# A change to a kernel

A Trainium2 kernel in raw Bass. Each change is traced through the code before it is run; then its result is given, and at the end why.

## The inputs

From the reference program:

~~~python
kernel_name = 'mk_metaformer_d2_conv_nchw128_0a6681'
~~~

The reference program's inputs, by name, type and shape:

~~~text
x: float32 [2, 128, 64, 64]
L0_conv_b1_offw: float32 [2, 128, 1, 1]
L0_conv_b1_offb: float32 [2]
L0_conv_b1_modw: float32 [1, 128, 1, 1]
L0_conv_b1_modb: float32 [1]
L0_conv_b1_regw: float32 [256, 128, 1, 1]
L0_conv_b1_gng: float32 [256]
L0_conv_b1_gnb: float32 [256]
L0_conv_b2_offw: float32 [2, 128, 1, 1]
L0_conv_b2_offb: float32 [2]
L0_conv_b2_modw: float32 [1, 128, 1, 1]
L0_conv_b2_modb: float32 [1]
L0_conv_b2_regw: float32 [256, 128, 1, 1]
L0_conv_b2_gng: float32 [256]
L0_conv_b2_gnb: float32 [256]
L0_conv_b3_offw: float32 [18, 128, 3, 3]
L0_conv_b3_offb: float32 [18]
L0_conv_b3_modw: float32 [9, 128, 3, 3]
L0_conv_b3_modb: float32 [9]
L0_conv_b3_regw: float32 [256, 128, 3, 3]
L0_conv_b3_gng: float32 [256]
L0_conv_b3_gnb: float32 [256]
L0_conv_b4_offw: float32 [98, 128, 7, 7]
L0_conv_b4_offb: float32 [98]
L0_conv_b4_modw: float32 [49, 128, 7, 7]
L0_conv_b4_modb: float32 [49]
L0_conv_b4_regw: float32 [256, 128, 7, 7]
L0_conv_b4_gng: float32 [256]
L0_conv_b4_gnb: float32 [256]
L0_conv_pool_w: float32 [256, 128, 1, 1]
L0_conv_pool_gng: float32 [256]
L0_conv_pool_gnb: float32 [256]
L0_conv_fuse_w: float32 [128, 1280, 1, 1]
L0_conv_fuse_gng: float32 [128]
L0_conv_fuse_gnb: float32 [128]
L0_ffn_router_w: float32 [128, 8]
L0_ffn_router_b: float32 [8]
L0_ffn_expert_w: float32 [8, 128, 128]
L0_ffn_expert_b: float32 [8, 128]
L1_conv_in_proj_w: float32 [512, 128]
L1_conv_dwconv_w: float32 [512, 1, 5, 5]
L1_conv_conv1d_w: float32 [256, 1, 4]
L1_conv_conv1d_b: float32 [256]
L1_conv_x_proj_w: float32 [40, 256]
L1_conv_dt_proj_w: float32 [256, 8]
L1_conv_dt_proj_b: float32 [256]
L1_conv_A_log: float32 [256, 16]
L1_conv_D: float32 [256]
L1_conv_out_proj_w: float32 [128, 256]
L1_conv_ca_fc1_w: float32 [16, 256]
L1_conv_ca_fc2_w: float32 [256, 16]
L1_conv_sa_conv_w: float32 [1, 2, 7]
L1_ffn_gate_w: float32 [64, 128]
L1_ffn_gate_b: float32 [64]
L1_ffn_weight1: float32 [64, 129, 512]
L1_ffn_weight2: float32 [64, 513, 128]
~~~

## The kernel

This version passes the check below. Parts that the changes do not touch are left out, as marked.

~~~python
from contextlib import ExitStack
import numpy as np
import concourse.bass as bass
from concourse import mybir
ALU = mybir.AluOpType
ACT = mybir.ActivationFunctionType
F32 = mybir.dt.float32
I32 = mybir.dt.int32
AX_X = mybir.AxisListType.X
P = 128
B = 2
H = W = 64
# ... lines 13 to 17 left out
GROUPS = TILES // TPG
# ... lines 19 to 22 left out
BRANCHES = [("b4", 7), ("b3", 3), ("b1", 1), ("b2", 1)]
TAPS_OF = [k * k for _, k in BRANCHES]
TAPS = sum(TAPS_OF)
FIRST_TAP = [sum(TAPS_OF[:i]) for i in range(len(BRANCHES))]
# ... lines 27 to 70 left out
def table_writer(sp, tables, t):
# ... lines 72 to 84 left out
    def image(b, part, index):
        count = TILES // B // TABLE_PARTS
        r, v, h = index // 4, index // 2 % 2, index % 2
# ... lines 88 to 103 left out
    for tap in work[part * share:(part + 1) * share]:
# ... lines 105 to 149 left out
def image_norm(nc, ident, d, tables, t, fu):
# ... lines 151 to 155 left out
    with ExitStack() as ctx:
# ... lines 157 to 178 left out
        def _(sp):
# ... lines 180 to 193 left out
            for part in range(TABLE_PARTS):
                sp.wait_ge(normed, (part + 1) * (GPB // TABLE_PARTS))
                for index in range(8):
                    image(0, part, index)
# ... lines 198 to 227 left out
        def _(dve):
# ... lines 229 to 231 left out
            for g in range(GROUPS):
# ... lines 233 to 240 left out
                dve.sem_inc(moments, 1)
# ... lines 242 to 249 left out
                dve.sem_inc(normed, 1)
# ... lines 251 to 295 left out
SLOTS_IN = len(BRANCHES) + 1
COLS_GN = SLOTS_IN * HALVES
TERMS = len(BRANCHES) * HALVES
# ... lines 299 to 317 left out
def deformable(nc, d, ident, tables, t, fu, xp_dram, y_dram, stats_sb, mean_sb):
# ... lines 319 to 337 left out
    LAST_TAP = [t0 + taps - 1 for t0, taps in zip(FIRST_TAP, TAPS_OF)]
    VT = TPG // 2
    AT = TPG - VT
    LAG = 2
    BEHIND = 1
    ROWS = SPAN // W
    with ExitStack() as ctx:
# ... lines 345 to 351 left out
        index_sb = sb("index", [P, 2, TAPS, TPG], I32)
# ... lines 353 to 404 left out
        acc_free = sem("acc_free")
        y_counted = sem("y_counted")
        y_free = sem("y_free")
        stored = [sem(f"stored{br}") for br in range(len(BRANCHES))]
# ... lines 409 to 419 left out
        def group_loop(eng, unit, after=lambda g, ring, tap: None):
# ... lines 421 to 435 left out
        def _(sp):
            _, image = table_writer(sp, tables, t)
            def load_strip(b, gl):
                row = slice(gl * ROWS, gl * ROWS + STRIP_ROWS) if isinstance(gl, int) else bass.ds(gl * ROWS, STRIP_ROWS)
                sp.dma_start(strip[:], xp_dram[:, b, row, :]).then_inc(strip_loaded, 16)
            def load_tap(g, tap, pair):
                sp.wait_ge(multiplied, g * TAPS + tap + 3)
                at = slice(tap, tap + 1) if isinstance(tap, int) else bass.ds(tap, 1)
                sp.dma_start(tapw[pair][:].unsqueeze(1), d["tap_w"][:, at, :]).then_inc(tap_loaded[pair], 16)
            def store(b, gl, br):
                at = slice(gl * SPAN, (gl + 1) * SPAN) if isinstance(gl, int) else bass.ds(gl * SPAN, SPAN)
                sp.wait_ge(acc_free, (b * GPB + gl) * len(BRANCHES) + br + 4)
                for h in range(HALVES):
                    sp.dma_start(y_dram[br][b, h, :, at], y_sb[br][:, h, :]).then_inc(stored[br], 16)
            def settle(b, gl, br):
                sp.wait_ge(stored[br], (b * GPB + gl + 1) * (16 * HALVES))
                sp.sem_inc(y_free, 1)
# ... lines 453 to 460 left out
            def serve(b, gl, nb, ngl):
                g = b * GPB + gl
                first = LAG if g > 0 else LAG + 6 * SLOTS
                for tap in range(LAG, first):
                    load_tap(g, tap, tap % 2)
                    at = tap - LAG - 2
# ... lines 467 to 478 left out
                for rounds in (LOOPS[LAG] if g > 0 else 0, LOOPS[LAG + SLOTS * LOOPS[LAG]]) if g < LOOPED else ():
# ... lines 480 to 485 left out
                for tap in range(tap, TAPS):
                    load_tap(g, tap, tap % 2)
                    hidden(g, tap)
                    if tap == LAST_TAP[0] + 5:
# ... lines 490 to 492 left out
                for tap in range(LAG):
                    load_tap(g + 1, tap, tap % 2)
                    hidden(g + 1, tap)
                for br in range(1, len(BRANCHES)):
                    store(b, gl, br)
                for br in range(1, len(BRANCHES)):
                    settle(b, gl, br)
            for tap in range(LAG):
# ... lines 501 to 505 left out
            sp.sem_inc(y_free, 2 * len(BRANCHES))
# ... lines 507 to 511 left out
        def _(pool):
            def unit(g, ring, use, tap, slot, pair):
                n = g * TAPS + tap
                if g == GPB and isinstance(tap, int) and tap == 0:
# ... lines 516 to 518 left out
                pool.sem_inc(fetch, 1)
# ... lines 520 to 526 left out
        def _(dve):
# ... lines 528 to 533 left out
            def unit(g, ring, use, tap, slot, pair):
                n = g * TAPS + tap
                if isinstance(tap, int) and tap == 0:
# ... lines 537 to 540 left out
                if not isinstance(tap, int) or tap + 2 < TAPS:
                    deal(ring, tap + 2, (slot + 2) % SLOTS)
                elif g + 1 < GROUPS:
# ... lines 544 to 547 left out
                if not isinstance(tap, int) or tap + SLOTS < TAPS:
                    list_rows(ring, tap + SLOTS, slot)
                elif g + 1 < GROUPS:
# ... lines 551 to 562 left out
                nc.vector.tensor_tensor(sampled[pair][:], left, part_ps[:, :, 1, :], ALU.add).then_inc(summed, 1)
# ... lines 564 to 571 left out
            def count(g, br):
                done = g * len(BRANCHES) + br
                dve.wait_ge(acc_free, done + 4)
                for h in range(HALVES):
                    nc.vector.bn_stats(stats_sb[:, br, h, bass.ds((g + 1) * 6, 6)],
                                       y_sb[br][:, h, :]).then_inc(y_counted, 1)
# ... lines 578 to 612 left out
            def factors(c):
# ... lines 614 to 625 left out
                dve.sem_inc(raw_free, 1)
            def weights(c, ring):
# ... lines 628 to 634 left out
                dve.sem_inc(weight_ready, 1)
# ... lines 636 to 653 left out
            def hidden(at):
                v = nc.vector
                f, k = fusing(at, 8)
                if at == 1:
                    dve.wait_ge(y_counted, 1 + 2 * HALVES * (len(BRANCHES) - 1) + GPB * len(BRANCHES) * HALVES)
# ... lines 659 to 665 left out
                    dve.sem_inc(spread, 1)
                elif at == 4:
# ... lines 668 to 673 left out
                elif at == 7:
                    dve.wait_ge(meant, 3)
                    v.tensor_tensor(gmv[:, :, 1], gmv[:, :, 1], aside_ps[:, 0:COLS_GN], ALU.add).then_inc(spread, 1)
                elif at == 9:
# ... lines 678 to 685 left out
                elif k == 0:
# ... lines 687 to 689 left out
                elif at == FUSED_AT:
                    dve.wait_ge(fused_counted, GPB)
                    v.bn_aggr(mvf[:], stats_f[:]).then_inc(spread, 1)
                elif at == FUSED_AT + 2:
# ... lines 694 to 699 left out
                elif at == FUSED_AT + 5:
                    dve.wait_ge(meant, 6)
                    v.tensor_tensor(gmf[:, 1:2], gmf[:, 1:2], aside_ps[:, 0:1], ALU.add).then_inc(spread, 1)
                elif at == FUSED_AT + 8:
# ... lines 704 to 723 left out
            dve.sem_inc(summed, SLOTS)
# ... lines 725 to 728 left out
            for tap in range(2):
                deal(0, tap, tap)
            dve.sem_inc(y_counted, 1 + HALVES * (len(BRANCHES) - 1))
            for b in range(B):
                nc.vector.tensor_reduce(total[:, b:b + 1], fu.xpad[:, b, HALO:HALO + H, HALO:HALO + W],
                                        mybir.AxisListType.XY, ALU.add).then_inc(reduced, 1)
            dve.wait_ge(reduced, B)
            nc.vector.tensor_scalar(mean_sb[:], total[:], 1.0 / L, None, ALU.mult).then_inc(averaged, 1)
            group_loop(dve, unit, after)
            for late in range(1, len(BRANCHES)):
                count(GROUPS - 1, late)
            dve.wait_ge(y_counted, HALVES * ((GROUPS + 2) * len(BRANCHES) - 2) + 1)
        @block.tensor
        def _(pe):
            pe.sem_inc(turned, 2)
            pe.sem_inc(multiplied, 4)
            def turn(g, tap, pair):
                n = g * TAPS + tap
                pe.wait_ge(operand, n + 1)
                pe.wait_ge(summed, n + SLOTS + 1)
                for j in range(TPG):
                    t = nc.tensor.transpose(turn_ps[:, j * TILE:(j + 1) * TILE], sampled[pair][:, j, :],
                                            ident[:])
                t.then_inc(turned, 1)
            def multiply(g, tap, pair, use, first=False, last=False, br=0):
                n = g * TAPS + tap
                pe.wait_ge(tap_loaded[pair], (use + 1) * 16)
                pe.wait_ge(operand, n + 2)
                if first:
                    pe.wait_ge(acc_free, g * len(BRANCHES) + br + 3)
                for h in range(HALVES):
                    m = nc.tensor.matmul(acc_ps[:, h, :], tapw[pair][:, h * P:(h + 1) * P],
                                         turned_sb[pair][:], start=first, stop=last, skip_group_check=not (first or last))
                m.then_inc(multiplied, 1)
            def known(g, tap):
                br = max(i for i, t0 in enumerate(FIRST_TAP) if t0 <= tap)
                multiply(g, tap, tap % 2, g * (TAPS // 2) + tap // 2, tap == FIRST_TAP[br], tap == LAST_TAP[br], br)
            pe.wait_ge(cleared, CLEARS)
            def hidden(at):
                f, k = fusing(at, 1)
                if at == 0:
                    pe.wait_ge(sorted_out, GROUPS * TPG * SORTS)
                    pe.wait_ge(fu.loaded, 16 * fu.LOADS)
                    pe.wait_ge(averaged, 1)
                    for h in range(HALVES):
                        m = nc.tensor.matmul(aside_ps[:, h:h + 1], fu.pool_w[:, h * P:(h + 1) * P], mean_sb[:, 0:1],
                                             start=True, stop=True)
                    m.then_inc(meant, 1)
                elif at == 3:
                    pe.wait_ge(spread, 1)
                    nc.tensor.matmul(aside_ps[:, 0:2 * COLS_GN], fu.average[:], mvs[:].rearrange("p c k -> p (c k)"),
                                     start=True, stop=True).then_inc(meant, 1)
                elif at == 6:
                    pe.wait_ge(spread, 2)
                    nc.tensor.matmul(aside_ps[:, 0:COLS_GN], fu.average[:], apart[:],
                                     start=True, stop=True).then_inc(meant, 1)
                elif at == 11:
                    pe.wait_ge(rooted, 1 + HALVES)
                    for h in range(HALVES):
                        m = nc.tensor.matmul(aside_ps[:, 0:1], fu.fuse_w[:, TERMS + h, :], pooled[:, h:h + 1],
                                             start=(h == 0), stop=(h == HALVES - 1))
                    m.then_inc(meant, 1)
                elif k is not None and k < TERMS // 2:
                    pe.wait_ge(term_active, f * TERMS + 2 * k + 2)
                    if k == 0:
                        pe.wait_ge(rooted, 4)
                        if f > 0:
                            pe.wait_ge(fused_done, f)
                    for i in (2 * k, 2 * k + 1):
                        m = nc.tensor.matmul(aside_ps[:], fu.fuse_w[:, i, :], fu.terms[i], start=i == 0,
                                             stop=i == TERMS - 1, skip_group_check=0 < i < TERMS - 1)
                    m.then_inc(terms_summed, 1)
                elif at == FUSED_AT + 1:
                    pe.wait_ge(spread, 5)
                    nc.tensor.matmul(aside_ps[:, 0:2], fu.average_f[:], mvf[:], start=True, stop=True)\
                        .then_inc(meant, 1)
                elif at == FUSED_AT + 4:
                    pe.wait_ge(spread, 6)
                    nc.tensor.matmul(aside_ps[:, 0:1], fu.average_f[:], apart[:, 0:1], start=True, stop=True)\
                        .then_inc(meant, 1)
# ... lines 809 to 814 stand in the diff
                        if c == 1:
                            begin = LAG + 1
# ... lines 817 to 829 stand in the diff
            act.wait_ge(cleared, CLEARS)
            def stage(c, half, shifts=range(KMAX)):
                row = half * (STRIP_ROWS - HALF_ROWS)
                if c == 1:
                    shift_rows(nc, t, fu.xpad[:, 0, ROWS + row:ROWS + row + HALF_ROWS, :], shifts)
                    return
                if shifts[0] == 0:
                    act.wait_ge(strip_loaded, 16 * (c - 1))
                shift_rows(nc, t, strip[:, row:row + HALF_ROWS, :], shifts)
                if half == 1 and shifts[-1] == KMAX - 1:
                    act.wait_ge(t.patched, 2 * KMAX * (c + 1))
                    act.sem_inc(strip_free, 1)
            def weigh(g, use, tap, slot):
                act.wait_ge(dealt, g * TAPS + tap + 1)
                act.wait_ge(gathered[slot], (use + 1) * (16 * TPG))
                for v in range(4):
                    if v == 2:
                        act.wait_ge(summed, g * TAPS + tap + SLOTS)
                    for j in range(VT, TPG):
                        src = corners[slot][:, j, v, :]
                        dst = src if v < 2 else part_ps[:, j, v - 2, :]
                        nc.scalar.activation(dst, src, ACT.Copy,
                                             scale=share[slot][:, j - VT, v:v + 1]).then_inc(weighed_a, 1)
            def operands(g, tap, pair):
                n = g * TAPS + tap
                act.wait_ge(multiplied, n + 3)
                act.wait_ge(turned, n + 3)
                nc.scalar.activation(turned_sb[pair][:], turn_ps[:], ACT.Copy).then_inc(operand, 1)
            def copy_out(g, br):
                done = g * len(BRANCHES) + br
                if done < 0:
                    act.sem_inc(acc_free, 1)
                    return
                if done == 0:
                    act.wait_ge(t.written[1], 16 * TABLE_PUTS)
                act.wait_ge(multiplied, g * TAPS + LAST_TAP[br] + 5)
                act.wait_ge(y_free, done + 1 + len(BRANCHES))
                act.wait_ge(y_counted, counted_before(g, br))
# ... lines 868 to 889 stand in the diff
                    act.wait_ge(spread, 3)
                    nc.scalar.activation(std[:], gmv[:, :, 1], ACT.Sqrt, bias=eps_sb[:]).then_inc(rooted, 1)
                elif at == 10:
                    act.wait_ge(spread, 4)
                    for h in range(HALVES):
                        c = TERMS + h
                        nc.scalar.activation(pooled[:, h:h + 1], mvs[:, c, 0:1], ACT.Relu, bias=shift[:, c:c + 1],
                                             scale=scale[:, c:c + 1]).then_inc(rooted, 1)
                elif at == 13:
                    act.wait_ge(meant, 4)
                    nc.scalar.activation(pooled_part[:], aside_ps[:, 0:1], ACT.Copy).then_inc(rooted, 1)
                elif k is not None and k < TERMS // 2:
                    if k == 0:
                        act.wait_ge(rooted, 4)
                    act.wait_ge(terms_loaded[k], (f + 1) * 32)
                    for i in (2 * k, 2 * k + 1):
                        nc.scalar.activation(fu.terms[i], fu.terms[i], ACT.Relu, bias=shift[:, i:i + 1],
                                             scale=scale[:, i:i + 1]).then_inc(term_active, 1)
                elif k == TERMS // 2 + 2:
                    act.wait_ge(terms_summed, (f + 1) * (TERMS // 2))
                    nc.scalar.activation(fu.norm0[:, f * SPAN:(f + 1) * SPAN], aside_ps[:], ACT.Identity,
                                         bias=pooled_part[:]).then_inc(fused_done, 1)
                elif at == FUSED_AT + 7:
                    act.wait_ge(spread, 7)
                    nc.scalar.activation(std[:, 0:1], gmf[:, 1:2], ACT.Sqrt, bias=eps_sb[:]).then_inc(rooted, 1)
            def after(g, ring, tap):
                if g >= LOOPED:
                    hidden(since(g, tap))
                for half, c in ((1, g + 1), (0, g + 2)):
                    if c < GROUPS and tap == SORT_AT[half]:
                        sort(nc, act, t, c, half)
                if g == 0 and tap == 1:
                    sort(nc, act, t, 1, 0)
                    stage(1, 1)
                if g + 2 >= GROUPS:
                    return
                if tap == STAGE_AT[0]:
                    stage(g + 2, 0)
                shift = 2 * (tap - STAGE_AT[1])
                if 0 <= shift < KMAX:
# ... lines 930 to 937 stand in the diff
        eps_sb = sb("eps", [P, 1])
        gmean = sb("gmean", [P, cols])
        gvar = sb("gvar", [P, cols])
        apart = sb("apart", [P, cols])
        std = sb("std", [P, cols])
        rstd = sb("rstd", [P, cols])
        ps = [pb(f"ps{i}", [P, 512]) for i in range(3)]
        averaged = sem("averaged")
        steps = sem("steps")
        rooted = sem("rooted")
        squared = sem("squared")
        spread = sem("spread")
        block = ctx.enter_context(nc.Block())
        @block.tensor
        def _(pe):
            nc.tensor.matmul(ps[0][:, 0:cols], average[:], mean[:], start=True, stop=True).then_inc(averaged, 1)
            nc.tensor.matmul(ps[1][:, 0:cols], average[:], var[:], start=True, stop=True).then_inc(averaged, 1)
            pe.wait_ge(squared, 1)
            nc.tensor.matmul(ps[2][:, 0:cols], average[:], apart[:], start=True, stop=True).then_inc(averaged, 1)
        @block.scalar
        def _(act):
            act.wait_ge(spread, 1)
            nc.scalar.activation(std[:], gvar[:], ACT.Sqrt, bias=eps_sb[:]).then_inc(rooted, 1)
        @block.vector
        def _(dve):
            own = Tally(dve, steps)
            own.done(nc.vector.memset(eps_sb[:], eps))
            dve.wait_ge(averaged, 2)
            own.done(nc.vector.tensor_copy(gmean[:], ps[0][:, 0:cols]))
            own.settle()
            own.done(nc.vector.tensor_tensor(apart[:], mean[:], gmean[:], ALU.subtract))
            own.settle()
            nc.vector.tensor_tensor(apart[:], apart[:], apart[:], ALU.mult).then_inc(squared, 1)
            own.done(nc.vector.tensor_copy(gvar[:], ps[1][:, 0:cols]))
            own.settle()
            dve.wait_ge(averaged, 3)
            nc.vector.tensor_tensor(gvar[:], gvar[:], ps[2][:, 0:cols], ALU.add).then_inc(spread, 1)
            dve.wait_ge(rooted, 1)
            own.done(nc.vector.reciprocal(rstd[:], std[:]))
            own.settle()
            own.done(nc.vector.tensor_tensor(scale[:], rstd[:], gamma[:], ALU.mult))
            own.settle()
            own.done(nc.vector.tensor_tensor(apart[:], gmean[:], scale[:], ALU.mult))
            own.settle()
            own.done(nc.vector.tensor_tensor(shift[:], beta[:], apart[:], ALU.subtract))
            own.settle()
EXPERTS = 8
def mix_tokens(nc, d, ident, fu, images, norm, x_dram, out_dram):
    E = EXPERTS
    RING = 6
    GROUPS = len(images) * GPB
    with ExitStack() as ctx:
        sb, pb, sem = tools(nc, ctx, "mx")
        expert_w = sb("expert_w", [P, E * P])
        expert_b = sb("expert_b", [TPG * E, TPG, P])
        router_w = sb("router_w", [P, E])
        router_b = sb("router_b", [P, E])
        number = sb("number", [P, E])
        eps1 = sb("eps1", [P, 1])
        eps2 = sb("eps2", [P, 1])
        x = [sb(f"x{r}", [P, SPAN]) for r in range(RING)]
        nrm1 = [sb(f"nrm1_{s}", [P, TPG, P]) for s in range(2)]
        nrm2 = [sb(f"nrm2_{s}", [P, TPG, P]) for s in range(2)]
        stats1 = sb("stats1", [P, TPG, 6])
        stats2 = sb("stats2", [P, TPG, 6])
        mv1 = sb("mv1", [P, TPG, 2])
        mv2 = sb("mv2", [P, TPG, 2])
        std1 = sb("std1", [P, TPG])
        std2 = sb("std2", [P, TPG])
        rstd1 = sb("rstd1", [P, TPG])
        rstd2 = sb("rstd2", [P, TPG])
        xn = [sb(f"xn{s}", [P, SPAN]) for s in range(2)]
        top_at = sb("top_at", [P, TPG, 8], mybir.dt.uint32)
        logit = sb("logit", [P, TPG, E])
        peak = sb("peak", [P, TPG])
        z = sb("z", [P, TPG, E])
        ez = sb("ez", [P, TPG, E])
        total = sb("total", [P, TPG])
        prob = sb("prob", [P, TPG, E])
        top = sb("top", [P, TPG, 8])
# ... lines 1018 to 1102 left out
        def _(pe):
# ... lines 1104 to 1131 left out
            def turn_back1(g):
# ... lines 1133 to 1135 left out
                elif g >= 1:
# ... lines 1137 to 1251 left out
        def _(dve):
# ... lines 1253 to 1269 left out
            def spread1(g):
# ... lines 1271 to 1277 left out
                dve.sem_inc(moments1, 1)
            def spread2(g):
# ... lines 1280 to 1286 left out
                dve.sem_inc(moments2, 1)
            def norm1(g):
# ... lines 1289 to 1297 left out
                dve.sem_inc(normed1, 1)
            def norm2(g):
# ... lines 1300 to 1308 left out
                dve.sem_inc(normed2, 1)
# ... lines 1310 to 1352 left out
            def finish(g):
                dve.wait_ge(accumulated, TPG * (g + 1))
                v.tensor_tensor(x[g % RING][:], x[g % RING][:], out_ps[:], ALU.add).then_inc(mixed, 1)
            for i in rounds():
# ... lines 1357 to 1376 left out
                if real(i):
                    finish(i)
# ... lines 1379 to 1493 left out
class SampleTiles:
    def __init__(self, nc, ctx):
# ... lines 1496 to 1504 left out
        self.outs = sb("outs", [P, len(BRANCHES), HALVES, SPAN])
        self.conv_ps = pb("conv_ps", [P, 2, 256])
        self.y = [self.outs[:, br] for br in range(len(BRANCHES))]
# ... lines 1508 to 1537 left out
def project_and_filter(nc, d, ident, norm, u_dram, total_sb, peak_sb, ztotal_sb, zpeak_sb):
# ... lines 1539 to 1544 left out
    BEHIND = 4
# ... lines 1546 to 1551 left out
    with ExitStack() as ctx:
# ... lines 1553 to 1618 left out
        def _(pe):
# ... lines 1620 to 1651 left out
            for m in range(CHUNKS):
# ... lines 1653 to 1655 left out
                if m >= BEHIND:
                    turn(m - BEHIND)
            for m in range(CHUNKS - BEHIND, CHUNKS):
                turn(m)
        @block.scalar
        def _(act):
# ... lines 1662 to 1703 left out
            for m in range(CHUNKS):
# ... lines 1705 to 1708 left out
                if m >= BEHIND:
                    add_up(m - BEHIND)
                scale(m)
            for m in range(CHUNKS - BEHIND, CHUNKS):
                add_up(m)
        @block.vector
        def _(dve):
# ... lines 1716 to 1724 left out
            for first in range(0, CHUNKS, 2):
                both = (first, first + 1)
                for k, tap in enumerate(v_taps[:-1]):
# ... lines 1728 to 1736 left out
                    if k in PEAK_AT and first >= BEHIND and is_z(first - BEHIND):
                        peak_z(first - BEHIND + PEAK_AT.index(k))
# ... lines 1739 to 1742 left out
                for m in both:
                    dve.wait_ge(steps, own.n - 1 if m == first else own.n)
                    dve.sem_inc(joined, 1)
# ... lines 1746 to 1757 left out
            for m in range(CHUNKS - BEHIND, CHUNKS):
# ... lines 1759 to 2102 left out
def scan(nc, tag, d, b, ident, delta_sb, dut_sb, bt_sb, c_dram):
# ... lines 2104 to 2107 left out
    with ExitStack() as ctx:
# ... lines 2109 to 2172 left out
        def _(pool):
            pool.sem_inc(read_done, RING)
# ... lines 2175 to 2186 left out
        def _(dve):
            v = nc.vector
            dve.sem_inc(scanned, RING)
# ... lines 2190 to 2192 left out
            def keep_carry(u, n, h, r):
                dve.wait_ge(scanned, u + 1 + RING)
                dve.sem_inc(settled, 1)
# ... lines 2196 to 2203 left out
            def advance(ch, n, s):
                k = ch * STATES + n
                for h in range(HALVES):
# ... lines 2207 to 2216 left out
                    elif not isinstance(n, int) or n > 0:
                        keep_carry(u - 1, n - 1, 1, 2 * (1 - s) + 1)
                    elif ch > 0:
                        keep_carry(u - 1, STATES - 1, 1, 3)
                    if isinstance(n, int) and n == 0 and ch > 0:
                        keep_y(ch - 1, h)
                if not isinstance(n, int) or n + 2 < STATES:
                    multiply(ch, n + 2, s)
                elif ch + 1 < CHUNKS:
# ... lines 2226 to 2234 left out
        def _(pe):
            pe.sem_inc(turned, RING)
            pe.sem_inc(added, RING)
# ... lines 2238 to 2247 left out
            def gather(ch, n, s, h):
                u = (ch * STATES + n) * HALVES + h
                first = isinstance(n, int) and n == 0
                last = isinstance(n, int) and n == STATES - 1
# ... lines 2252 to 2260 left out
            def step(ch, n, s):
                k = ch * STATES + n
                ends = isinstance(n, int) and n == STATES - 1 and ch == CHUNKS - 1
                if not ends:
                    turn(k + 1, 1 - s, 0)
                if not isinstance(n, int) or n > 0:
                    gather(ch, n - 1, 1 - s, 1)
                elif ch > 0:
# ... lines 2269 to 2274 left out
            for ch in range(CHUNKS):
                states(pe, ch, step)
            gather(CHUNKS - 1, STATES - 1, 1, 1)
def gate_and_project(nc, tag, d, b, ident, xs_sb, yt_sb, u_dram, gate_dram, x_dram, x):
    with ExitStack() as ctx:
# ... lines 2280 to 2321 left out
        def _(dve):
# ... lines 2323 to 2340 left out
            def finish(c):
                dve.wait_ge(product, c + 1)
                dve.wait_ge(x_loaded[c // 2], 16)
                v.tensor_tensor(x[:, cols(c)], x[:, cols(c)], out_ps[c % 2][:], ALU.add).then_inc(summed, 1)
            weigh(0)
            dve.wait_ge(w_loaded, 32)
            for c in range(GPB):
# ... lines 2348 to 2350 left out
                if c >= 1:
                    finish(c - 1)
            finish(GPB - 1)
# ... lines 2354 to 2385 left out
def convolutions(nc, d, ident, x2, out):
    def scratch(name, shape):
        return nc.dram_tensor(name, shape, F32, kind="Internal").ap()
    y_dram = [scratch(f"y_{n}", [B, HALVES, P, L]) for n, _ in BRANCHES]
# ... lines 2390 to 2393 left out
    with ExitStack() as ctx:
        sb, _, _ = tools(nc, ctx, "l1")
        conv1_sb = sb("conv1", [P, HALVES, B, CONV1])
        with ExitStack() as c1:
            sb1, _, _ = tools(nc, c1, "l1b")
            stats_sb = sb1("stats", [P, len(BRANCHES), HALVES, (GROUPS + 1) * 6])
# ... lines 2400 to 2439 left out
def norm_and_choose(nc, d, ident, x, tok_sb, chosen, pooled_sb, w1, w2, w_loaded, bias1, bias_loaded):
# ... lines 2441 to 2446 left out
    with ExitStack() as ctx:
# ... lines 2448 to 2613 left out
        def _(dve):
            v = nc.vector
            own = Tally(dve, steps)
            def count(k):
# ... lines 2618 to 2624 left out
                dve.sem_inc(moments, 1)
            def normalise(k):
# ... lines 2627 to 2634 left out
                dve.sem_inc(normed, 1)
# ... lines 2636 to 2663 left out
def specialists(nc, d, ident, pooled_sb, back_sb, w1, w2, w_loaded, bias1, bias_loaded):
    ROWS = B * EPG
    with ExitStack() as ctx:
# ... lines 2667 to 2741 left out
        def _(dve):
# ... lines 2743 to 2750 left out
            dve.sem_inc(pre_done, 2)
            dve.sem_inc(out_done, 2)
# ... lines 2753 to 2772 left out
        def _(act):
            act.sem_inc(active, 2)
# ... lines 2775 to 2843 left out
def shape_constants():
# ... lines 2845 to 2847 left out
    for _, k in BRANCHES:
        for tap in range(k * k):
# ... lines 2850 to 2854 left out
def laid_out(i):
# ... lines 2856 to 2861 left out
    d["ob"] = np.concatenate([bias_columns(i[f"{c}{n}_offb"], i[f"{c}{n}_modb"]) for n, _ in BRANCHES])[None]
    d["base"], d["rowb"] = shape_constants()
    d["tap_w"] = np.concatenate([i[f"{c}{n}_regw"].reshape(O, P, -1).transpose(1, 2, 0) for n, _ in BRANCHES], 1)
    order = [["b1", "b2", "b3", "b4"].index(n) for n, _ in BRANCHES] + [4]
    fw = i[c + "fuse_w"][:, :, 0, 0].reshape(P, SLOTS_IN, HALVES, P)[:, order]
    d["fuse_w"] = fw.transpose(3, 1, 2, 0).reshape(P, SLOTS_IN * HALVES, P)
    for out, key in (("gn_gamma", "gng"), ("gn_beta", "gnb")):
        g = np.stack([i[f"{c}{n}_{key}"] for n, _ in BRANCHES] + [i[f"{c}pool_{key}"]])
# ... lines 2870 to 2923 left out
~~~

## The check

Each version is built for the chip and then run in the instruction-level simulator with its race detector on. The run must end, and the outputs must be finite and agree with the reference within bounds. A version can fail by a data race, a semaphore race, a deadlock, NaN or inf, wrong values, a read of memory that it has not written, or a refusal by the build. The simulator fills memory that was never written with NaN and refuses most reads of bytes that still belong to an earlier tile. The race detector takes semaphore waits and drains, with what follows from them, as order. Queue order serves between TensorE's matmuls and transposes, except in the row-tile case below; on another engine it does not order a compute instruction's write after an earlier compute instruction's read, whatever the distance. It also counts as data races, when nothing orders them, two engines on one PSUM bank and 32-partition quadrant, reads included; two matmuls from different row tiles of one tiling mode into one bank and quadrant; and two Pool instructions in which different Q7 cores both read or both write the same 16 partitions, the cores being counted from each operand's start partition. A wait on an engine's compute instruction covers its earlier compute instructions. Most reads of SBUF or PSUM bytes last written under another tensor's name are refused, padding included.

## Change 1, to the kernel above

~~~diff
--- before.py
+++ after.py
@@ -809,6 +809,10 @@
             convolve(nc, pe, t, 1, 0, 0, 1)
             for g in range(GROUPS):
                 for tap in range(TAPS):
+                    if tap >= BEHIND:
+                        known(g, tap - BEHIND)
+                    elif g > 0:
+                        known(g - 1, TAPS + tap - BEHIND)
                     turn(g, tap, tap % 2)
                     for half, c in ((0, g + 2), (1, g + 1), (1, g + 2)):
                         begin, end = CONV_AT[half]
@@ -817,13 +821,9 @@
                         at = tap - TAPS if half == 1 and c == g + 2 else tap
                         if c < GROUPS and begin <= at < end:
                             convolve(nc, pe, t, c, half, at - begin, end - begin)
-                    if tap >= LAG:
-                        known(g, tap - LAG)
-                    elif g > 0:
-                        known(g - 1, TAPS + tap - LAG)
                     if g >= LOOPED:
                         hidden(since(g, tap))
-            for tap in range(TAPS - LAG, TAPS):
+            for tap in range(TAPS - BEHIND, TAPS):
                 known(GROUPS - 1, tap)
         @block.scalar
         def _(act):
@@ -868,22 +868,16 @@
                 nc.scalar.activation(y_sb[br][:], acc_ps[:], ACT.Copy).then_inc(acc_free, 1)
             def counted_before(g, br):
                 return HALVES * ((g + 1) * len(BRANCHES) + br - 1) + 1
-            def finish(g, step):
-                if step < BEHIND:
-                    operands(g, TAPS - BEHIND + step, (TAPS - BEHIND + step) % 2)
-                elif g + 1 < GROUPS:
-                    operands(g + 1, step - BEHIND, (step - BEHIND) % 2)
-                copy_out(g, len(BRANCHES) - 3 + step)
-                if step == LAG - 1:
-                    copy_out(g, len(BRANCHES) - 1)
             def unit(g, ring, use, tap, slot, pair):
                 weigh(g, use, tap, slot)
-                if isinstance(tap, int) and tap < LAG:
-                    finish(g - 1, tap)
-                    return
-                operands(g, tap - BEHIND, 1 - pair)
-                if isinstance(tap, int) and tap - LAG - 1 in LAST_TAP:
-                    copy_out(g, LAST_TAP.index(tap - LAG - 1))
+                if isinstance(tap, int) and tap < BEHIND:
+                    operands(g - 1, TAPS - BEHIND + tap, 1 - pair)
+                else:
+                    operands(g, tap - BEHIND, 1 - pair)
+                if isinstance(tap, int) and tap <= BEHIND:
+                    copy_out(g - 1, len(BRANCHES) - 1 - BEHIND + tap)
+                if isinstance(tap, int) and tap - BEHIND - 1 in LAST_TAP:
+                    copy_out(g, LAST_TAP.index(tap - BEHIND - 1))
             def hidden(at):
                 f, k = fusing(at, 0)
                 if at == 8:
@@ -930,8 +924,9 @@
                     stage(g + 2, 1, range(shift, min(shift + 2, KMAX)))
             stage(1, 0)
             group_loop(act, unit, after)
-            for step in range(LAG):
-                finish(GROUPS - 1, step)
+            operands(GROUPS - 1, TAPS - BEHIND, (TAPS - BEHIND) % 2)
+            for br in range(len(BRANCHES) - 1 - BEHIND, len(BRANCHES)):
+                copy_out(GROUPS - 1, br)
 def group_moments(nc, tag, average, mean, var, gamma, beta, scale, shift, cols, eps):
     with ExitStack() as ctx:
         sb, pb, sem = tools(nc, ctx, tag)
~~~

### Trace

1. The diff, in order.
- PE loop: `known` for the previous tap moves ahead of `turn(g, tap, ...)`, and its lag goes from LAG = 2 to BEHIND = 1. It touches acc_ps, tapw, turned_sb, and the waits on tap_loaded, operand and acc_free.
- PE tail: `range(TAPS - BEHIND, TAPS)`, so one trailing multiply instead of two.
- ACT: `finish` is removed. `unit` now calls `operands` one tap behind, `copy_out(g - 1, ...)` for taps 0 and 1, and in-group copies at LAST_TAP + 2. It touches turned_sb, turn_ps, y_sb, operand and acc_free.
- ACT tail: one `operands`, then `copy_out` for br in range(2, 4).

2. Constants. BRANCHES has k = 7, 3, 1, 1, so TAPS_OF = [49, 9, 1, 1], TAPS = 60, FIRST_TAP = [0, 49, 58, 59] and LAST_TAP = [48, 57, 58, 59]. In this function BEHIND is 1, and len(BRANCHES) is 4.

3. The turn/operand chain. PE starts with `pe.sem_inc(turned, 2)` and `pe.sem_inc(multiplied, 4)`. Turn n brings turned to n + 3, and multiply n brings multiplied to n + 5. `operands` n waits for turned >= n + 3, which is turn n, and for multiplied >= n + 3, which is multiply n - 2, the last reader of turned_sb[pair]. Both are the right events.
At g = 0, tap 0, the new code calls operands(-1, 59, 1 - pair) with pair 0, so buffer 1, the same call `finish(-1, 0)` made. With n = -1 it waits for 2 and 2, both given at the start, and supplies the first operand increment. Then operands n leaves operand at n + 2, which is what `pe.wait_ge(operand, n + 2)` in `multiply` wants. `turn` n wants n + 1, so turn_ps has been read by operands n - 1. This chain stays ordered.

4. Does the new PE order itself close a cycle through operand? PE runs turn(0), known(0), turn(1), known(1). known(0) needs operands 0, issued by ACT in unit 1 after weigh(1). weigh(1) at v == 2 waits for summed >= 1 + SLOTS. DVE starts with `dve.sem_inc(summed, SLOTS)`, so this is the sum of tap 0, which does not need multiply 0 by the printed lines. operands 0 then needs turned >= 3, met by turn 0. No circle from this semaphore.

5. Tap weights. `load_tap` of tap t waits for multiplied >= t + 3, which is multiply t - 2, the previous user of that tapw buffer. For taps 0 and 1 the initial 4 covers thresholds 3 and 4. multiply 0 waits for tap_loaded[0] >= 16, delivered before it. Sound.

6. acc_free, who gives it. For `done < 0`, `copy_out` does `act.sem_inc(acc_free, 1)` and returns. These are the starting credits. Before the change, finish(-1, 0) called copy_out(-1, 1), with done = -3. finish(-1, 1) called copy_out(-1, 2) and then, because step == LAG - 1, copy_out(-1, 3), with done = -2 and -1. That is three increments.
After the change the condition is `tap <= BEHIND`, so taps 0 and 1 only. Tap 0 calls copy_out(-1, 4 - 1 - 1 + 0 = 2), with done = -2. Tap 1 calls copy_out(-1, 3), with done = -1. That is two increments.

7. Is some other start value hidden in lines left out? Consumers fix it. `store` reads y_sb[br] after acc_free >= done + 4, and `count` waits for the same done + 4. In the passing code copy number `done` brings the value to X + 3 + done + 1, where X is any other initial credit. An X of 1 would let the store pass before its own copy; an X below 0 is impossible. So X is 0. The hunks add no acc_free increment anywhere.

8. Who needs the third credit? In `multiply`, `if first: pe.wait_ge(acc_free, g * len(BRANCHES) + br + 3)`. known(0, 0) has br = 0 and tap == FIRST_TAP[0], so it waits for acc_free >= 3.
PE at g = 0, tap 0: `tap >= BEHIND` is false and g > 0 is false, so turn 0 is issued. At tap 1: known(0, 0) comes first and needs 3.
ACT unit 0: weigh, operands(-1), acc_free becomes 1. Unit 1: weigh, operands 0 (turned is 3), acc_free becomes 2. Unit 2: operands(0, 1) waits for turned >= 4, which is turn 1. PE has turn 1 behind known(0, 0). ACT's next acc_free increment is the real copy_out(0, 0), reached when tap - 2 = 48, at tap 50. It also waits for multiplied >= 53. Therefore PE waits for 3 with the value at 2, and ACT waits for PE.

9. Could ACT's `after` or a credit by another engine free it? The printed `after` does sorting, staging and, for late groups, `hidden`, whose increments are rooted, term_active and fused_done. No acc_free there. The multiply's wait is met by nothing.

10. Remaining places. In the steady state the number of copies per group is right: br 0 at tap 50, br 1 at tap 59, br 2 and br 3 at taps 0 and 1 of the next group, each after operands of LAST_TAP + 1, whose turn follows the multiply of LAST_TAP on PE. The tail has br 2 and br 3, matching. So the order of copies is done = 0, 1, 2, ... but every value would be one short: copy `done` leaves acc_free at done + 3, while store and count want done + 4. That shortage agrees with step 8: the third prologue credit vanished because branch 1's copy moved from the next group's tap 0 into its own group at tap 59, where g = -1 is never run.

11. Does anything fail earlier? Up to the stall PE has done turn 0 only, and ACT has done operands -1 and 0. turn_ps, turned_sb and part_ps are accessed with the same waits as analysed in step 3. group_loop's body is left out, but taps 0 and 1 are plain integers there, since the old `isinstance(tap, int) and tap < LAG` covered them. No race or unwritten read stands before the stall.

12. Weighing. The operand and turn reordering holds. The missing credit stops PE at its first multiply on every schedule, and ACT, then SP and the rest, stall behind it. Expected: the run deadlocks.

Verdict before the run: it deadlocks (chance of passing: 3 in 100).

### Result

The version deadlocked.

~~~text
DeadlockException: Deadlock detected!
simulate(): machine quiescent with 16 timeline(s) still parked — deadlock:
  Core 0: ACT waits for PE, PE waits for ACT.
  The program has branches, so an instruction said to be still to come may never run.
  Core 0: ACT is stuck at I-35642 (Activation, kernel.py:857): df_turned (Sem134) is 3 and must be >= 4. PE I-22621 (Matmult, kernel.py:750) would add 1, but comes 6 instructions after I-22614, where PE is stuck; 958 more instructions would add to it.
  Core 0: PE is stuck at I-22614 (Matmult, kernel.py:760): df_acc_free (Sem137) is 2 and must be >= 3. ACT I-35877 (Activation, kernel.py:868) would add 1, but comes 166 instructions after I-35642, where ACT is stuck; 63 more instructions would add to it.
  Core 0: PL is stuck at I-3634 (EventSemaphore, just before kernel.py:521): df_summed (Sem133) is 7 and must be >= 8. DVE I-11044 (TensorTensor, kernel.py:563) adds 1 on each pass of its loop, and DVE is stuck in that loop at I
~~~

## Trying a fix

Steps 6 and 8 found this: PE at line 760 needs `df_acc_free` >= 3 but has 2, while ACT at 857 needs `df_turned` >= 4. A repair must supply one starting credit, before `group_loop`, since `copy_out(-1, 1)` is never called; later thresholds then match again.

~~~diff
--- before.py
+++ after.py
@@ -924,4 +924,5 @@
                     stage(g + 2, 1, range(shift, min(shift + 2, KMAX)))
             stage(1, 0)
+            copy_out(-1, 1)
             group_loop(act, unit, after)
             operands(GROUPS - 1, TAPS - BEHIND, (TAPS - BEHIND) % 2)
~~~

`copy_out(-1, 1)` has done = -3, so it only adds the third credit; copy `done` again leaves acc_free at done + 4. The copies at taps 50 and 59 follow the multiplies they wait for, and the next branch waits for them. The remaining risk is in left-out lines: tap 50 has to be a plain integer in `group_loop`, and `convolve` or `sort` could close a cycle with the shorter lag. Both seem unlikely. Chance of passing: 86 in 100.

The patched version passed the check.

The pass confirms that one more starting credit cures the deadlock and that the shorter lag stands in the simulator; the patched version was not run on a chip. The patch adds no wait and gives up no part of the change. The forecast's doubt about tap 50 and about `convolve` or `sort` rested on left-out lines, and no failure came from them. A plain `act.sem_inc(acc_free, 1)` at the same place would do as well. The credit need not stand before `group_loop`, as the try says: it has only to come before ACT's wait in `operands(0, 1)`, and before the change it was given inside `unit`, at tap 0.

## Why change 1 failed

The first matmul of a branch waits for copies counted from a start value, so the prologue must give exactly the credits that `pe.wait_ge(acc_free, g * len(BRANCHES) + br + 3)` assumes. Before the change `finish(-1, 0)` and `finish(-1, 1)` gave all of them, through `copy_out` for branches 1, 2 and 3. A chip would hang too: the Trainium skill's page "Debugging Trainium Hangs" lists an unsatisfiable set of semaphore waits as a cause. That hang was not run.

The trace in hindsight. Step 8 decided it, resting on the count of two credits in step 6. Step 3, "the same call `finish(-1, 0)` made", holds, since TAPS - BEHIND = 59 is odd. Step 7's inference that no other credit exists is settled by the value in the message. Step 11 rested in part on the left-out body of `group_loop`, and the message shows no earlier failure. Its "PE has done turn 0 only" is true of the tap chain alone, since `convolve(nc, pe, t, 1, 0, 0, 1)` stands before PE's loop; and step 3 did not analyse part_ps, whose wait on summed appears in step 4. The steady-state order in step 10 is borne out in the simulator by the patched version's pass.

To carry over. When a change shortens a pipeline lag and rewrites prologue calls that also hand out starting credits, count the credits for negative indices against the first consumer's threshold, and check which increments stand behind that wait.
